# A change to a kernel

A Trainium2 kernel in Tile for eight cores. Each change is traced through the code before it is run; then its result is given, and at the end why.

## The inputs

From the reference program:

~~~python
kernel_name = 'mk_conv_seq_d2_conv_nchw64_120fea'
~~~

The reference program's inputs, by name, type and shape, before any split over the cores:

~~~text
x: bfloat16 [16, 64, 128, 128]
L0_conv_bias: bfloat16 [1, 64, 1, 1]
L0_conv_up_filter: bfloat16 [12, 12]
L0_conv_dn_filter: bfloat16 [12, 12]
L1_conv_ln1_w: bfloat16 [1, 64, 1, 1]
L1_conv_ln1_b: bfloat16 [1, 64, 1, 1]
L1_conv_pw1_w: bfloat16 [128, 64]
L1_conv_pw1_b: bfloat16 [128]
L1_conv_dw_w: bfloat16 [128, 1, 3, 3]
L1_conv_dw_b: bfloat16 [128]
L1_conv_sca_w: bfloat16 [64, 64]
L1_conv_sca_b: bfloat16 [64]
L1_conv_pw2_w: bfloat16 [64, 64]
L1_conv_pw2_b: bfloat16 [64]
L1_conv_ln2_w: bfloat16 [1, 64, 1, 1]
L1_conv_ln2_b: bfloat16 [1, 64, 1, 1]
L1_conv_pw3_w: bfloat16 [128, 64]
L1_conv_pw3_b: bfloat16 [128]
L1_conv_pw4_w: bfloat16 [64, 64]
L1_conv_pw4_b: bfloat16 [64]
L1_conv_beta1: bfloat16 [1, 64, 1, 1]
L1_conv_beta2: bfloat16 [1, 64, 1, 1]
~~~

## The kernel

This version passes the check below.

~~~python
import numpy as np
import ml_dtypes
import concourse.bass as bass
from concourse import mybir
from concourse.libnrt import PhysicalAddress, get_dma_mask_from_physical
from concourse.replica_groups import logical_to_physical_core_id
BF = mybir.dt.bfloat16
F32 = mybir.dt.float32
F16 = mybir.dt.float16
ACT = mybir.ActivationFunctionType
ALU = mybir.AluOpType
AX = mybir.AxisListType
SLOPE = 0.2
GAIN = float(np.float32(np.sqrt(2.0)))
EPS = 1e-6
HW = 128 * 128
def input_shard_spec():
    return {"x": (("core_a", "core_b", "hbm"), None, None, None)}
ZB = 12
def _consts():
    bf = ml_dtypes.bfloat16
    z = (np.arange(152)[None, :] == np.arange(128)[:, None] + ZB).astype(bf)
    pair = (np.arange(128)[:, None] % 64 == np.arange(128)[None, :] % 64).astype(np.float32)
    cmask = np.zeros((128, 9), np.float32)
    for hh in range(2):
        b = hh * 64
        row = 0 if hh == 0 else 2
        for d in range(3):
            cmask[b + 0, d * 3 + 0] = -1
            cmask[b + 1, d * 3 + 2] = -1
            cmask[b + 2, row * 3 + d] = -1
        cmask[b + 3, row * 3 + 0] = 1
        cmask[b + 4, row * 3 + 2] = 1
    indc = np.zeros((128, 4), np.float32)
    indr = np.zeros((128, 128), np.float32)
    for hh in range(2):
        b = hh * 64
        indc[b + 0] = [1, 0, 1, 0]
        indc[b + 1] = [0, 1, 0, 1]
        indr[b + 2] = 1
        indr[b + 3, 0] = 1
        indr[b + 4, 127] = 1
    return z, pair, cmask, indc.astype(bf), indr.astype(bf)
def kernel(tc, ins, outs):
    nc = tc.nc
    out = outs[0]
    x = ins["x"]
    z_c, pair_c, cmask_c, indc_c, indr_c = _consts()
    from contextlib import ExitStack
    es = ExitStack()
    with es:
        pool = lambda name, bufs: es.enter_context(tc.sbuf_pool(name=name, bufs=bufs))
        cst = pool("cst", 1)
        xin = pool("xin", 4)
        s1p = pool("s1p", 4)
        yp = pool("yp", 6)
        big = pool("big", 1)
        xpp = pool("xpp", 2)
        gp = pool("gp", 1)
        wk = pool("wk", 4)
        jk = pool("jk", 2)
        sm = pool("sm", 2)
        psp = es.enter_context(tc.psum_pool(name="psp", bufs=4))
        es.enter_context(tc.manual_schedule(engines={mybir.EngineType.PE}))
        def ps():
            return psp.tile([128, 1024], F32, name="pst")
        busy = {"A": 0.0, "V": 0.0}
        def spend(e, n):
            busy[e] += n * (0.83 if e == "A" else 1.04) + 60
        def pick(n):
            e = "A" if busy["A"] + n * 0.83 <= busy["V"] + n * 1.04 else "V"
            spend(e, n)
            return e
        def copy(dst, src, n):
            if pick(n) == "A":
                nc.scalar.activation(dst, src, ACT.Copy)
            else:
                nc.vector.tensor_copy(dst, src)
        def relu(dst, src, n):
            if pick(n) == "A":
                nc.scalar.activation(dst, src, ACT.Relu)
            else:
                nc.vector.tensor_scalar(out=dst, in0=src, scalar1=0.0, scalar2=None, op0=ALU.max)
        NCH = 4
        land = [nc.dram_tensor(f"land{s}", [NCH, 8, 2, 128, 1024], BF) for s in range(2)]
        XC = 16
        def load_x(s):
            res = []
            for ch in range(64 // XC):
                t = xin.tile([128, XC, 128], BF, name="xch")
                n = 4 if s == 0 and ch == 0 else XC
                for o in range(0, XC, n):
                    c0 = ch * XC + o
                    nc.sync.dma_start(t[:, o:o + n], x[s, c0:c0 + n].rearrange("c h w -> h c w"))
                    nc.gpsimd.tensor_tensor(out=t[:, o:o + n], in0=t[:, o:o + n],
                                            in1=biasb[:, c0:c0 + n, None].to_broadcast([128, n, 128]), op=ALU.add)
                res.append(t)
            return res
        def bcast(name, n, key, eng=nc.scalar):
            t = cst.tile([128, n], BF, name=name)
            eng.dma_start(t[:], bass.AP(ins[key], 0, [[0, 128], [1, n]]))
            return t
        def const(name, arr, dt, eng=nc.scalar):
            d = nc.inline_tensor(arr, name=name + "_d")
            t = cst.tile(list(arr.shape), dt, name=name)
            eng.dma_start(t[:], d[:])
            return t
        fu = bcast("fu", 144, "L0_conv_up_filter")
        Z = const("Z", z_c, BF)
        biasb = bcast("biasb", 64, "L0_conv_bias")
        fd = bcast("fd", 144, "L0_conv_dn_filter")
        identb = Z[:, ZB:ZB + 128]
        xsA = load_x(0)
        def factors(f, name, scale_u, scale_v):
            f3 = f[:].rearrange("p (a b) -> p a b", a=12)
            u = cst.tile([128, 14], F32, name=name + "u")
            v = cst.tile([128, 14], F32, name=name + "v")
            nc.gpsimd.memset(u[:], 0.0)
            nc.gpsimd.memset(v[:], 0.0)
            nc.vector.tensor_reduce(out=u[:, 1:13], in_=f3, axis=AX.X, op=ALU.add)
            s = cst.tile([128, 1], F32, name=name + "s")
            def rest():
                nc.vector.tensor_reduce(out=v[:, 1:13], in_=f3.rearrange("p a b -> p b a"), axis=AX.X, op=ALU.add)
                nc.vector.tensor_reduce(out=s[:], in_=u[:, 1:13], axis=AX.X, op=ALU.add)
                nc.vector.reciprocal(s[:], s[:])
                nc.vector.tensor_scalar(out=v[:], in0=v[:], scalar1=s[:], scalar2=scale_v, op0=ALU.mult, op1=ALU.mult)
                if scale_u != 1.0:
                    nc.vector.tensor_scalar(out=u[:], in0=u[:], scalar1=scale_u, scalar2=None, op0=ALU.mult)
            return u, v, rest
        def up_band(u, name):
            e0 = cst.tile([128, 7], F32, name=name + "e0")
            e1 = cst.tile([128, 6], F32, name=name + "e1")
            nc.vector.tensor_tensor(out=e0[:], in0=u[:, 0:13:2], in1=u[:, 1:14:2], op=ALU.add)
            nc.vector.tensor_tensor(out=e1[:], in0=u[:, 1:12:2], in1=u[:, 2:13:2], op=ALU.add)
            t = cst.tile([128, 256], BF, name=name)
            tv = t[:].rearrange("p (r a) -> p r a", a=2)
            for a, e, d0 in ((0, e0, 0), (1, e1, 1)):
                for k in range(7 - d0):
                    m = Z[:, ZB + d0 + k - 3:ZB + d0 + k - 3 + 128]
                    if k == 0:
                        nc.vector.tensor_scalar(out=tv[:, :, a], in0=m, scalar1=e[:, 0:1], scalar2=None, op0=ALU.mult)
                    else:
                        nc.vector.scalar_tensor_tensor(out=tv[:, :, a], in0=m, scalar=e[:, k:k + 1], in1=tv[:, :, a],
                                                       op0=ALU.mult, op1=ALU.add)
            return t
        def dn_band(u, name, eng=nc.vector):
            e = cst.tile([128, 13], F32, name=name + "e")
            eng.tensor_tensor(out=e[:], in0=u[:, 0:13], in1=u[:, 1:14], op=ALU.add)
            t = cst.tile([128, 70], BF, name=name)
            for k in range(13):
                c = ZB - 6 + k - 5
                m = Z[:, c:c + 139:2]
                if k == 0:
                    eng.tensor_scalar(out=t[:], in0=m, scalar1=e[:, 0:1], scalar2=None, op0=ALU.mult)
                else:
                    eng.scalar_tensor_tensor(out=t[:], in0=m, scalar=e[:, k:k + 1], in1=t[:], op0=ALU.mult, op1=ALU.add)
            return t
        def composite(A, D, scale, name):
            at = cst.tile([128, 256], BF, name=name + "at")
            pt = ps()
            for hi in range(2):
                nc.tensor.matmul(pt[:, hi * 128:(hi + 1) * 128], lhsT=A[:, hi * 128:(hi + 1) * 128], rhs=identb, start=True, stop=True)
            nc.scalar.activation(at[:], pt[:, 0:256], ACT.Copy)
            nc.tensor.matmul(pt[:, 512:579], lhsT=at[:, 0:128], rhs=D[:, 3:70], start=True, stop=False, skip_group_check=True)
            nc.tensor.matmul(pt[:, 573:640], lhsT=at[:, 128:256], rhs=D[:, 0:67], start=False, stop=True, skip_group_check=True)
            t = cst.tile([128, 128], BF, name=name)
            nc.scalar.activation(t[:], pt[:, 512:640], ACT.Copy, scale=scale)
            return t
        uu, uv, rest_u = factors(fu, "fu", 1.0, 1.0)
        Au = up_band(uu, "Au")
        rest_u()
        Av = up_band(uv, "Av")
        du, dv, rest_d = factors(fd, "fd", 0.5 * GAIN * (1.0 - SLOPE), 0.5)
        rest_d()
        Du = dn_band(du, "Du")
        Dv = dn_band(dv, "Dv")
        busy["V"] += 11000
        M = {}
        dwb = bcast("dwb", 1152, "L1_conv_dw_w", nc.sync)
        b1b = bcast("b1b", 128, "L1_conv_pw1_b", nc.sync)
        beta1b = bcast("beta1b", 64, "L1_conv_beta1", nc.sync)
        beta2b = bcast("beta2b", 64, "L1_conv_beta2", nc.sync)
        pair = const("pair", pair_c, F32, nc.sync)
        cmask = const("cmask", cmask_c, F32, nc.sync)
        indc = const("indc", indc_c, BF, nc.sync)
        indr = const("indr", indr_c, BF, nc.sync)
        vecs = cst.tile([128, 16], BF, name="vecs")
        keys64 = ["L1_conv_ln1_w", "L1_conv_ln1_b", "L1_conv_ln2_w", "L1_conv_ln2_b", "L1_conv_sca_b",
                  "L1_conv_pw2_b", "L1_conv_pw4_b", "L1_conv_beta1", "L1_conv_beta2"]
        for i, k in enumerate(keys64):
            for hh in range(2):
                nc.sync.dma_start(vecs[hh * 64:hh * 64 + 64, i:i + 1], bass.AP(ins[k], 0, [[1, 64], [1, 1]]))
        for j, k in enumerate(["L1_conv_dw_b", "L1_conv_pw3_b", "L1_conv_pw1_b"]):
            for hh in range(2):
                nc.sync.dma_start(vecs[hh * 64:hh * 64 + 64, 9 + 2 * j:11 + 2 * j], bass.AP(ins[k], 0, [[1, 64], [64, 2]]))
        dwp = cst.tile([128, 2, 9], BF, name="dwp")
        for hh in range(2):
            nc.sync.dma_start(dwp[hh * 64:hh * 64 + 64], bass.AP(ins["L1_conv_dw_w"], 0, [[9, 64], [576, 2], [1, 9]]))
        raws = {}
        for key, rows in (("pw1", 128), ("pw3", 128), ("pw2", 64), ("pw4", 64), ("sca", 64)):
            raw = cst.tile([rows, 2, 64], BF, name=key + "r")
            nc.sync.dma_start(raw[:], bass.AP(ins[f"L1_conv_{key}_w"], 0, [[64, rows], [0, 2], [1, 64]]))
            raws[key] = raw
        mhalf = cst.tile([128, 1], F32, name="mhalf")
        nc.gpsimd.memset(mhalf[:], -0.5)
        T3 = big.tile([128, 3, 66, 2, 64], BF, name="T3")
        for wj in range(3):
            nc.gpsimd.memset(T3[:, wj, 0, 0, :], 0.0)
            nc.gpsimd.memset(T3[:, wj, 65, 1, :], 0.0)
        P = {}
        def prep():
            vec = cst.tile([128, 16], F32, name="vec")
            nc.gpsimd.tensor_copy(vec[:, 0:15], vecs[:, 0:15])
            P["ln1w"], P["ln1b"], P["ln2w"], P["ln2b"], P["scab"], pw2b, pw4b, bt1, bt2 = [vec[:, i:i + 1] for i in range(9)]
            P["dwbias"], P["pw3b"], P["pw1b"] = vec[:, 9:11], vec[:, 11:13], vec[:, 13:15]
            dwsum = cst.tile([128, 2], F32, name="dwsum")
            nc.vector.tensor_reduce(out=dwsum[:], in_=dwp[:], axis=AX.X, op=ALU.add)
            P["dwsum"] = dwsum
            def wT(pt, o, key, rows):
                raw = raws[key]
                nc.tensor.matmul(pt[:, o:o + rows], lhsT=raw[:].rearrange("p a b -> p (a b)"), rhs=Z[0:rows, ZB:ZB + rows],
                                 start=True, stop=True)
            pt = ps()
            for o, key, rows in ((0, "pw1", 128), (128, "pw3", 128), (256, "pw2", 64), (320, "pw4", 64), (384, "sca", 64)):
                wT(pt, o, key, rows)
            wt = cst.tile([128, 448], F32, name="wt")
            nc.vector.tensor_copy(wt[:], pt[:, 0:448])
            w1T, w3T, w2T, w4T, scaT = wt[:, 0:128], wt[:, 128:256], wt[:, 256:320], wt[:, 320:384], wt[:, 384:448]
            P["w3T"] = w3T
            def dup(t, q, name, scale):
                d = cst.tile([128, 2, 64], F32, name=name)
                nc.gpsimd.tensor_scalar(out=d[:], in0=t[:, None, q * 64:q * 64 + 64].to_broadcast([128, 2, 64]), scalar1=scale,
                                        scalar2=None, op0=ALU.mult)
                return d
            P["w1d"] = [dup(w1T, q, f"w1d{q}", 0.5) for q in range(2)]
            P["w3d"] = [dup(w3T, q, f"w3d{q}", 0.5) for q in range(2)]
            P["scad"] = dup(scaT, 0, "scad", 1.0 / HW)
            Wb = cst.tile([128, 9, 128], F32, name="Wb")
            nc.gpsimd.tensor_tensor(out=Wb[:], in0=dwb[:].rearrange("p (o t) -> p t o", t=9),
                                    in1=w1T[:, None, :].to_broadcast([128, 9, 128]), op=ALU.mult)
            P["Wb"] = Wb
            tmp = cst.tile([128, 128, 9], F32, name="cftmp")
            nc.gpsimd.tensor_tensor(out=tmp[:], in0=dwb[:].rearrange("p (o t) -> p o t", t=9),
                                    in1=cmask[:, None, :].to_broadcast([128, 128, 9]), op=ALU.mult)
            CF = cst.tile([128, 128], F32, name="CF")
            nc.vector.tensor_reduce(out=CF[:], in_=tmp[:], axis=AX.X, op=ALU.add)
            P["CF"] = CF
            w2b = cst.tile([128, 64], F32, name="w2b")
            nc.gpsimd.tensor_tensor(out=w2b[:], in0=w2T, in1=beta1b[:], op=ALU.mult)
            w4b = cst.tile([128, 64], F16, name="w4b")
            nc.gpsimd.tensor_tensor(out=w4b[:], in0=w4T, in1=beta2b[:], op=ALU.mult)
            bias2 = cst.tile([128, 1], F32, name="bias2")
            nc.gpsimd.tensor_tensor(out=bias2[:], in0=pw2b, in1=bt1, op=ALU.mult)
            bias4 = cst.tile([128, 1], F32, name="bias4")
            nc.gpsimd.tensor_tensor(out=bias4[:], in0=pw4b, in1=bt2, op=ALU.mult)
            P["w2b"], P["w4b"], P["bias2"], P["bias4"] = w2b, w4b, bias2, bias4
        def l0(s, xs):
            S1, Y = {}, {}
            def s1(g):
                xb = xs[g // 4]
                pt = ps()
                for k in range(4):
                    nc.tensor.matmul(pt[:, k * 256:(k + 1) * 256], lhsT=xb[:, (g % 4) * 4 + k, :], rhs=Au[:], start=True, stop=True)
                t = s1p.tile([128, 4, 256], BF, name="s1t")
                copy(t[:].rearrange("p a b -> p (a b)"), pt[:], 1024)
                S1[g] = t
            def s2(g):
                t = S1.pop(g)
                Y[g] = []
                for k2 in range(2):
                    pt = ps()
                    for k in range(2):
                        for hi in range(2):
                            o = (k * 2 + hi) * 256
                            nc.tensor.matmul(pt[:, o:o + 256], lhsT=t[:, k2 * 2 + k, hi * 128:(hi + 1) * 128], rhs=Av[:], start=True, stop=True)
                    y = yp.tile([128, 2, 2, 256], BF, name="yt")
                    relu(y[:].rearrange("p a b c -> p (a b c)"), pt[:], 1024)
                    Y[g].append(y)
            def s3(g):
                ys = Y.pop(g)
                c0 = g * 4
                pt = ps()
                for k in range(4):
                    y = ys[k // 2]
                    for wj in range(2):
                        o = (wj * 4 + k) * 128
                        nc.tensor.matmul(pt[:, o:o + 67], lhsT=y[:, k % 2, 0, wj * 128:(wj + 1) * 128], rhs=Du[:, 3:70],
                                         start=True, stop=False, skip_group_check=True)
                        nc.tensor.matmul(pt[:, o + 61:o + 128], lhsT=y[:, k % 2, 1, wj * 128:(wj + 1) * 128], rhs=Du[:, 0:67],
                                         start=False, stop=True, skip_group_check=True)
                src = pt[:].rearrange("p (w c h e) -> p w h e c", c=4, w=2, h=2)
                for wj in range(2):
                    copy(T3[:, wj, 1:65, :, c0:c0 + 4].rearrange("p e h c -> p h e c"), src[:, wj], 512)
            def p3(g):
                c0 = g * 8
                pt = ps()
                for k in range(8):
                    nc.tensor.matmul(pt[:, k * 128:(k + 1) * 128], lhsT=xs[c0 // 16][:, (c0 + k) % 16, :], rhs=M["u"][:], start=True, stop=True)
                copy(T3[:, 2, 1:65, :, c0:c0 + 8].rearrange("p e h c -> p h e c"),
                     pt[:].rearrange("p (c h e) -> p h e c", c=8, h=2), 1024)
            for g in range(18):
                if g < 16:
                    s1(g)
                if s == 0 and g == 2:
                    M["u"] = composite(Au, Du, SLOPE / (1.0 - SLOPE), "Mu")
                    M["v"] = composite(Av, Dv, 1.0, "Mv")
                if 0 <= g - 1 < 16:
                    s2(g - 1)
                if g >= 2:
                    s3(g - 2)
                    if g % 2 == 1:
                        p3((g - 3) // 2)
                yield
        def step4(XP, st):
            for wj in range(3):
                nc.gpsimd.tensor_copy(T3[:, wj, 0, 1, :], T3[:, wj, 64, 0, :])
                nc.gpsimd.tensor_copy(T3[:, wj, 65, 0, :], T3[:, wj, 1, 1, :])
            for g in range(9):
                pt = ps()
                rows = range(1 + 8 * g, 9 + 8 * g) if g < 8 else (0, 65)
                for k, rr in enumerate(rows):
                    o = k * 128
                    lhs = [T3[:, wj, rr].rearrange("p h c -> p (h c)") for wj in range(3)]
                    nc.tensor.matmul(pt[:, o:o + 128], lhsT=lhs[2], rhs=M["v"][:], start=True, stop=False, skip_group_check=True)
                    nc.tensor.matmul(pt[:, o:o + 67], lhsT=lhs[0], rhs=Dv[:, 3:70], start=False, stop=False, skip_group_check=True)
                    nc.tensor.matmul(pt[:, o + 61:o + 128], lhsT=lhs[1], rhs=Dv[:, 0:67], start=False, stop=True, skip_group_check=True)
                if g < 8:
                    copy(XP[:, 1 + 8 * g:9 + 8 * g, :].rearrange("p a b -> p (a b)"), pt[:], 1024)
                    xi = XP[:, 1 + 8 * g:9 + 8 * g, :].rearrange("p a b -> p (a b)")
                    for k in range(2):
                        nc.vector.bn_stats(st[:, 2 * g + k, :], xi[:, k * 512:(k + 1) * 512])
                        spend("V", 512)
                else:
                    copy(XP[:, 0:66:65, :], pt[:, 0:256].rearrange("p (a b) -> p a b", a=2), 256)
                yield
        def rstd(me, scale):
            pt = ps()
            nc.tensor.matmul(pt[:, 0:2], lhsT=pair[:], rhs=me[:], start=True, stop=True)
            tot = sm.tile([128, 2], F32, name="tot")
            nc.vector.tensor_scalar(out=tot[:], in0=pt[:, 0:2], scalar1=0.5 * scale, scalar2=None, op0=ALU.mult)
            ve = sm.tile([128, 1], F32, name="ve")
            nm = sm.tile([128, 1], F32, name="nm")
            nc.vector.tensor_scalar(out=nm[:], in0=tot[:, 0:1], scalar1=-1.0, scalar2=None, op0=ALU.mult)
            nc.vector.scalar_tensor_tensor(out=ve[:], in0=tot[:, 0:1], scalar=nm[:], in1=tot[:, 1:2], op0=ALU.mult, op1=ALU.add)
            nc.vector.tensor_scalar(out=ve[:], in0=ve[:], scalar1=0.0, scalar2=EPS, op0=ALU.max, op1=ALU.add)
            rs = sm.tile([128, 1], F32, name="rs")
            nc.gpsimd.tensor_tensor(out=rs[:], in0=ve[:], in1=mhalf[:], op=ALU.pow)
            return nm, rs
        def affine(nm, rs, w, b):
            sc = sm.tile([128, 1], F32, name="sc")
            nc.vector.tensor_tensor(out=sc[:], in0=rs[:], in1=w, op=ALU.mult)
            t = sm.tile([128, 1], F32, name="tt")
            nc.vector.scalar_tensor_tensor(out=t[:], in0=nm[:], scalar=sc[:], in1=b, op0=ALU.mult, op1=ALU.add)
            return sc, t
        taps = [(0, 0)] + [(dy, dx) for dy in (-1, 0, 1) for dx in (-1, 0, 1) if (dy, dx) != (0, 0)]
        def l1(s, XP, st, emit):
            xint = XP[:, 1:65, :].rearrange("p a b -> p (a b)")
            mv = sm.tile([128, 2], F32, name="mv")
            nc.vector.bn_aggr(mv[:], st[:].rearrange("p a b -> p (a b)"))
            nc.vector.scalar_tensor_tensor(out=mv[:, 1:2], in0=mv[:, 0:1], scalar=mv[:, 0:1], in1=mv[:, 1:2], op0=ALU.mult, op1=ALU.add)
            nm, rs = rstd(mv, 1.0)
            sc, t1 = affine(nm, rs, P["ln1w"], P["ln1b"])
            Wc = sm.tile([128, 9, 128], F16, name="Wc")
            nc.vector.tensor_scalar(out=Wc[:], in0=P["Wb"][:], scalar1=sc[:], scalar2=None, op0=ALU.mult)
            t1r = sm.tile([128, 128], F32, name="t1r")
            nc.vector.tensor_copy(t1r[:], t1[:].to_broadcast([128, 128]))
            yield
            pt = ps()
            for q in range(2):
                nc.tensor.matmul(pt[:, q:q + 1], lhsT=P["w1d"][q][:].rearrange("p a b -> p (a b)"), rhs=t1[:], start=True, stop=True)
            for q in range(2):
                nc.tensor.matmul(pt[:, 512 + q * 64:512 + q * 64 + 64], lhsT=t1r[:], rhs=P["w1d"][q][:, 0, :], start=True, stop=True)
            cr = sm.tile([128, 128], F32, name="cr")
            nc.vector.tensor_tensor(out=cr[:], in0=pt[:, 512:640], in1=b1b[:], op=ALU.add)
            CW = sm.tile([128, 128], F16, name="CW")
            nc.vector.tensor_tensor(out=CW[:], in0=cr[:], in1=P["CF"][:], op=ALU.mult)
            biasg = sm.tile([128, 2], F32, name="biasg")
            nc.vector.tensor_tensor(out=biasg[:], in0=pt[:, 0:2], in1=P["pw1b"], op=ALU.add)
            nc.vector.tensor_tensor(out=biasg[:], in0=biasg[:], in1=P["dwsum"][:], op=ALU.mult)
            nc.vector.tensor_tensor(out=biasg[:], in0=biasg[:], in1=P["dwbias"], op=ALU.add)
            yield
            g = gp.tile([128, 16, 2, 256], BF, name="gt")
            gacc = sm.tile([128, 16], F32, name="gacc")
            for t in range(16):
                pt = ps()
                pv = pt[:].rearrange("p (h q r w) -> p h q r w", h=2, q=2, r=2)
                rows = [2 * t, 32 + 2 * t]
                for q in range(2):
                    for ti, (dy, dx) in enumerate(taps):
                        tap = (dy + 1) * 3 + dx + 1
                        wo, wi, n = (0, 0, 128) if dx == 0 else ((1, 0, 127) if dx < 0 else (0, 1, 127))
                        for hh in range(2):
                            for j in range(2):
                                r0 = rows[j] + 1 + dy
                                nc.tensor.matmul(pv[j * 64:j * 64 + 64, hh, q, :, wo:wo + n],
                                                 lhsT=Wc[hh * 64:hh * 64 + 64, tap, q * 64:q * 64 + 64],
                                                 rhs=XP[hh * 64:hh * 64 + 64, r0:r0 + 2, wi:wi + n],
                                                 start=(ti == 0), stop=False, skip_group_check=True)
                    for hh in range(2):
                        for j in range(2):
                            cw = CW[hh * 64:hh * 64 + 64, q * 64:q * 64 + 64]
                            nc.tensor.matmul(pv[j * 64:j * 64 + 64, hh, q, :, 0:128:127], lhsT=cw,
                                             rhs=indc[hh * 64:hh * 64 + 64, :].rearrange("p (a b) -> p a b", a=2),
                                             start=False, stop=True, skip_group_check=True)
                            edge = (hh == 0 and rows[j] == 0, hh == 1 and rows[j] + 1 == 63)
                            if any(edge):
                                nc.tensor.matmul(pv[j * 64:j * 64 + 64, hh, q, 0 if edge[0] else 1, :], lhsT=cw,
                                                 rhs=indr[hh * 64:hh * 64 + 64, :],
                                                 start=False, stop=True, skip_group_check=True)
                ta = wk.tile([128, 2, 256], BF, name="ta")
                p2 = pt[:].rearrange("p (h q n) -> p h q n", h=2, q=2)
                nc.scalar.activation(ta[:], p2[:, :, 0, :], ACT.Identity, bias=biasg[:, 0:1])
                nc.vector.scalar_tensor_tensor(out=g[:, t], in0=p2[:, :, 1, :], scalar=biasg[:, 1:2], in1=ta[:],
                                               op0=ALU.add, op1=ALU.mult, accum_out=gacc[:, t:t + 1])
                spend("A", 512)
                spend("V", 512)
                yield
            gs = sm.tile([128, 1], F32, name="gs")
            nc.vector.tensor_reduce(out=gs[:], in_=gacc[:], axis=AX.X, op=ALU.add)
            yield
            pt = ps()
            nc.tensor.matmul(pt[:, 0:1], lhsT=P["scad"][:].rearrange("p a b -> p (a b)"), rhs=gs[:], start=True, stop=True)
            wsc = sm.tile([128, 1], F32, name="wsc")
            nc.scalar.activation(wsc[:], pt[:, 0:1], ACT.Sigmoid, bias=P["scab"])
            W2 = sm.tile([128, 64], F16, name="W2")
            nc.vector.tensor_scalar(out=W2[:], in0=P["w2b"][:], scalar1=wsc[:], scalar2=None, op0=ALU.mult)
            yield
            def second(W, src, sets, fin):
                pt = ps()
                row1 = 32 + 2 * sets[0]
                if s == 1:
                    nc.tensor.matmul(pt[:, 512:1024], lhsT=identb, rhs=xint[:, row1 * 128:row1 * 128 + 512], start=True, stop=False,
                                     skip_group_check=True)
                for i, gt in enumerate(src):
                    for hh in range(2):
                        for j in range(2):
                            o = j * 512 + i * 256
                            nc.tensor.matmul(pt[hh * 64:hh * 64 + 64, o:o + 256], lhsT=W[j * 64:j * 64 + 64, :],
                                             rhs=gt[j * 64:j * 64 + 64, hh, :], start=not (s == 1 and j == 1), stop=True,
                                             skip_group_check=True)
                for j in range(2):
                    fin(j, 32 * j + 2 * sets[0], pt[:, j * 512:(j + 1) * 512], s == 1 and j == 1)
            X2 = xint
            acc = sm.tile([128, 2, 16], F32, name="acc")
            def fin2(j, row, p, added):
                k = row // 4
                xr = xint[:, row * 128:row * 128 + 512]
                junk = jk.tile([128, 512], BF, name="junk")
                if added:
                    nc.scalar.activation(xr, p, ACT.Identity, bias=P["bias2"][:], accum_out=acc[:, 0, k:k + 1])
                    nc.vector.scalar_tensor_tensor(out=junk[:], in0=xr, scalar=1.0, in1=xr, op0=ALU.mult, op1=ALU.mult,
                                                   accum_out=acc[:, 1, k:k + 1])
                else:
                    nc.vector.scalar_tensor_tensor(out=xr, in0=p, scalar=P["bias2"][:], in1=xr, op0=ALU.add, op1=ALU.add,
                                                   accum_out=acc[:, 0, k:k + 1])
                    nc.scalar.activation(junk[:], xr, ACT.Square, accum_out=acc[:, 1, k:k + 1])
                spend("A", 600)
                spend("V", 512)
            for t in range(0, 16, 2):
                second(W2, [g[:, t], g[:, t + 1]], [t, t + 1], fin2)
                yield
            me = sm.tile([128, 2], F32, name="me")
            nc.vector.tensor_reduce(out=me[:], in_=acc[:], axis=AX.X, op=ALU.add)
            yield
            nm, rs = rstd(me, 1.0 / 8192)
            sc, t2 = affine(nm, rs, P["ln2w"], P["ln2b"])
            W3 = sm.tile([128, 128], F16, name="W3")
            nc.vector.tensor_scalar(out=W3[:], in0=P["w3T"], scalar1=sc[:], scalar2=None, op0=ALU.mult)
            yield
            pt = ps()
            for q in range(2):
                nc.tensor.matmul(pt[:, q:q + 1], lhsT=P["w3d"][q][:].rearrange("p a b -> p (a b)"), rhs=t2[:], start=True, stop=True)
            b3 = sm.tile([128, 2], F32, name="b3")
            nc.vector.tensor_tensor(out=b3[:], in0=pt[:, 0:2], in1=P["pw3b"], op=ALU.add)
            yield
            def fin4(j, row, p, added):
                if added:
                    nc.scalar.activation(X2[:, row * 128:row * 128 + 512], p, ACT.Identity, bias=P["bias4"][:])
                    spend("A", 512)
                    return
                nc.vector.scalar_tensor_tensor(out=X2[:, row * 128:row * 128 + 512], in0=p, scalar=P["bias4"][:],
                                               in1=X2[:, row * 128:row * 128 + 512], op0=ALU.add, op1=ALU.add)
                spend("V", 512)
            prev = None
            def finish():
                t, gts = prev
                second(P["w4b"], gts, [t, t + 1], fin4)
                if t % 4 == 2:
                    emit(s, t // 4, XP)
            for t in range(0, 16, 2):
                gts = []
                for tt in (t, t + 1):
                    pt = ps()
                    rows = [2 * tt, 32 + 2 * tt]
                    for q in range(2):
                        for hh in range(2):
                            for j in range(2):
                                o = hh * 512 + q * 256
                                nc.tensor.matmul(pt[j * 64:j * 64 + 64, o:o + 256], lhsT=W3[hh * 64:hh * 64 + 64, q * 64:q * 64 + 64],
                                                 rhs=X2[hh * 64:hh * 64 + 64, rows[j] * 128:rows[j] * 128 + 256],
                                                 start=True, stop=True, skip_group_check=True)
                    p2 = pt[:].rearrange("p (h q n) -> p h q n", h=2, q=2)
                    ta = wk.tile([128, 2, 256], BF, name="ta")
                    nc.scalar.activation(ta[:], p2[:, :, 0, :], ACT.Identity, bias=b3[:, 0:1])
                    g2 = wk.tile([128, 2, 256], BF, name="g2")
                    nc.vector.scalar_tensor_tensor(out=g2[:], in0=p2[:, :, 1, :], scalar=b3[:, 1:2], in1=ta[:], op0=ALU.add, op1=ALU.mult)
                    spend("A", 512)
                    spend("V", 512)
                    gts.append(g2)
                if prev is not None:
                    finish()
                prev = (t, gts)
                yield
            finish()
            yield
        outv = out.rearrange("(r s) c (h j k e) w -> s k r j h c (e w)", s=2, h=2, j=2, k=NCH)
        def gather(cc, s, ch, XP, sem, lands, in_dram):
            src = XP[:, 1:65, :].rearrange("p (j k e) w -> p k j (e w)", j=2, k=NCH)[:, ch]
            whole = [lands[r][j] for r in range(1, 8) for j in range(2)]
            for arm in tc.SwitchCoreId([mybir.EngineType.Pool, mybir.EngineType.SP], n=128):
                rank = arm.logical % 8
                me = arm.pa.phys
                tgt = logical_to_physical_core_id(arm.logical - rank, arm.node_id_4, trn_type="TRN2")
                if rank == 0:
                    cc.wait_entry_barrier(synchronizes=whole)
                    for j in range(2):
                        nc.sync.dma_start(outv[s, ch, 0, j], src[:, j])
                    inc = 0
                    for r in range(1, 8):
                        peer = logical_to_physical_core_id(arm.logical - rank + r, arm.node_id_4, trn_type="TRN2")
                        inc += 2 * bin(get_dma_mask_from_physical(peer, me)).count("1")
                    cc.wait_inc(sem, inc, acquire=whole)
                    for r in range(1, 8):
                        for j in range(2):
                            d = lands[r][j]
                            nc.sync.dma_start(outv[s, ch, r, j], d.rearrange("(h c) n -> h c n", h=2) if r in in_dram else d)
                else:
                    pa = PhysicalAddress.from_phys(tgt, node_id=arm.node_id_4)
                    for j in range(2):
                        cc.remote_dma(lands[rank][j], src[:, j], remote_sem=sem, pid=pa.pnc, routing_id=pa.rid,
                                      dma_engine_mask=get_dma_mask_from_physical(me, tgt))
        def dram_lands(s, ch):
            return [[land[s][ch, r, j] for j in range(2)] for r in range(8)]
        def new_xp():
            return xpp.tile([128, 66, 128], BF, name="XP"), sm.tile([128, 16, 6], F32, name="bst")
        def run(gen, n=1):
            for _ in range(n):
                if next(gen, "end") == "end":
                    return False
            return True
        with tc.collective(replica_groups=[list(range(8))], shared_outs=[land[0][:]], sems=NCH, alternate_barrier_sems=True) as cc:
            a0 = l0(0, xsA)
            run(a0, 8)
            prep()
            run(a0, 99)
            XA, stA = new_xp()
            run(step4(XA, stA), 99)
            b0 = l0(1, load_x(1))
            XB, stB = new_xp()
            def bseq():
                yield from b0
                yield from step4(XB, stB)
            b = bseq()
            a1 = l1(0, XA, stA, lambda s, ch, XP: gather(cc, s, ch, XP, cc.sems[ch], dram_lands(s, ch), range(8)))
            run(b)
            run(a1)
            run(b)
            run(a1)
            for t in range(16):
                run(a1)
                run(b)
            run(a1)
            run(b)
            run(a1)
            run(b)
            for t in range(8):
                run(a1)
                run(b)
            run(b, 99)
            lands = {}
            b1 = l1(1, XB, stB, lambda s, ch, XP: gather(cc2, s, ch, XP, cc2.sems[ch], *lands[ch]))
            run(b1)
            run(a1)
            run(b1)
            run(a1)
            run(b1)
            run(a1)
            for t in range(15):
                run(b1)
                if t % 2 == 0:
                    run(a1)
            run(a1, 99)
        run(b1)
        run(b1)
        run(b1, 8)
        lt = big.tile([128, 12, 2048], BF, name="T3")
        lx = [xin.tile([128, XC, 128], BF, name="xch") for _ in range(4)]
        lg = gp.tile([128, 16, 2, 256], BF, name="gt")
        units = [lt[:, k] for k in range(12)] + [t[:].rearrange("p a b -> p (a b)") for t in lx]
        units += [lg[:].rearrange("p a b c -> p (a b c)").rearrange("p (u n) -> p u n", u=4)[:, k] for k in range(4)]
        dram = list(range(8))
        split = lambda u: [u[:, 0:1024], u[:, 1024:2048]]
        it = iter(units)
        lands[0] = dram_lands(1, 0), range(8)
        for ch in range(1, NCH):
            us = [None] + [next(it, None) for r in range(1, 8)]
            lands[ch] = [split(u) if u is not None else dram_lands(1, ch)[r] for r, u in enumerate(us)], [r for r in range(8) if us[r] is None]
        with tc.collective(replica_groups=[list(range(8))], shared_outs=[land[1][:], lt[:], lg[:]] + [t[:] for t in lx], sems=NCH, alternate_barrier_sems=True) as cc2:
            run(b1, 999)
~~~

## The check

Each version is built for the chip and then run in the instruction-level simulator with its race detector on. The run must end, and the outputs must be finite and agree with the reference within bounds. A version can fail by a data race, a semaphore race, a deadlock, NaN or inf, wrong values, a read of memory that it has not written, or a refusal by the build. The simulator fills memory that was never written with NaN and refuses most reads of bytes that still belong to an earlier tile. Tile gives a tile its slot at its first write; tiles of one tag take their slots in the order in which the code first writes them, while other ready work may be reordered; a deadlock over slots is found when the kernel is built.

## Change 1, to the kernel above

~~~diff
--- before.py
+++ after.py
@@ -56,7 +56,7 @@
         yp = pool("yp", 6)
         big = pool("big", 1)
         xpp = pool("xpp", 2)
-        gp = pool("gp", 1)
+        gp = pool("gp", 2)
         wk = pool("wk", 4)
         jk = pool("jk", 2)
         sm = pool("sm", 2)
@@ -82,7 +82,7 @@
             else:
                 nc.vector.tensor_scalar(out=dst, in0=src, scalar1=0.0, scalar2=None, op0=ALU.max)
         NCH = 4
-        land = [nc.dram_tensor(f"land{s}", [NCH, 8, 2, 128, 1024], BF) for s in range(2)]
+        land = [nc.dram_tensor(f"land{s}", [NCH, 8, 128, 2048], BF) for s in range(2)]
         XC = 16
         def load_x(s):
             res = []
@@ -325,11 +325,18 @@
                     nc.tensor.matmul(pt[:, o:o + 67], lhsT=lhs[0], rhs=Dv[:, 3:70], start=False, stop=False, skip_group_check=True)
                     nc.tensor.matmul(pt[:, o + 61:o + 128], lhsT=lhs[1], rhs=Dv[:, 0:67], start=False, stop=True, skip_group_check=True)
                 if g < 8:
-                    copy(XP[:, 1 + 8 * g:9 + 8 * g, :].rearrange("p a b -> p (a b)"), pt[:], 1024)
                     xi = XP[:, 1 + 8 * g:9 + 8 * g, :].rearrange("p a b -> p (a b)")
-                    for k in range(2):
-                        nc.vector.bn_stats(st[:, 2 * g + k, :], xi[:, k * 512:(k + 1) * 512])
-                        spend("V", 512)
+                    junk = jk.tile([128, 1024], BF, name="junk")
+                    if pick(1100) == "A":
+                        nc.scalar.activation(xi, pt[:], ACT.Copy, accum_out=st[:, 0, g:g + 1])
+                    else:
+                        nc.vector.tensor_scalar(out=xi, in0=pt[:], scalar1=1.0, scalar2=None, op0=ALU.mult, op1=ALU.add,
+                                                accum_out=st[:, 0, g:g + 1])
+                    if pick(1100) == "A":
+                        nc.scalar.activation(junk[:], xi, ACT.Square, accum_out=st[:, 1, g:g + 1])
+                    else:
+                        nc.vector.scalar_tensor_tensor(out=junk[:], in0=xi, scalar=1.0, in1=xi, op0=ALU.mult, op1=ALU.mult,
+                                                       accum_out=st[:, 1, g:g + 1])
                 else:
                     copy(XP[:, 0:66:65, :], pt[:, 0:256].rearrange("p (a b) -> p a b", a=2), 256)
                 yield
@@ -356,9 +363,8 @@
         def l1(s, XP, st, emit):
             xint = XP[:, 1:65, :].rearrange("p a b -> p (a b)")
             mv = sm.tile([128, 2], F32, name="mv")
-            nc.vector.bn_aggr(mv[:], st[:].rearrange("p a b -> p (a b)"))
-            nc.vector.scalar_tensor_tensor(out=mv[:, 1:2], in0=mv[:, 0:1], scalar=mv[:, 0:1], in1=mv[:, 1:2], op0=ALU.mult, op1=ALU.add)
-            nm, rs = rstd(mv, 1.0)
+            nc.vector.tensor_reduce(out=mv[:], in_=st[:], axis=AX.X, op=ALU.add)
+            nm, rs = rstd(mv, 1.0 / 8192)
             sc, t1 = affine(nm, rs, P["ln1w"], P["ln1b"])
             Wc = sm.tile([128, 9, 128], F16, name="Wc")
             nc.vector.tensor_scalar(out=Wc[:], in0=P["Wb"][:], scalar1=sc[:], scalar2=None, op0=ALU.mult)
@@ -425,9 +431,9 @@
             W2 = sm.tile([128, 64], F16, name="W2")
             nc.vector.tensor_scalar(out=W2[:], in0=P["w2b"][:], scalar1=wsc[:], scalar2=None, op0=ALU.mult)
             yield
-            def second(W, src, sets, fin):
+            def second(W, src, first, fin):
                 pt = ps()
-                row1 = 32 + 2 * sets[0]
+                row1 = first[1]
                 if s == 1:
                     nc.tensor.matmul(pt[:, 512:1024], lhsT=identb, rhs=xint[:, row1 * 128:row1 * 128 + 512], start=True, stop=False,
                                      skip_group_check=True)
@@ -439,25 +445,25 @@
                                              rhs=gt[j * 64:j * 64 + 64, hh, :], start=not (s == 1 and j == 1), stop=True,
                                              skip_group_check=True)
                 for j in range(2):
-                    fin(j, 32 * j + 2 * sets[0], pt[:, j * 512:(j + 1) * 512], s == 1 and j == 1)
+                    fin(j, first[j], pt[:, j * 512:(j + 1) * 512], s == 1 and j == 1)
             X2 = xint
             acc = sm.tile([128, 2, 16], F32, name="acc")
             def fin2(j, row, p, added):
                 k = row // 4
                 xr = xint[:, row * 128:row * 128 + 512]
-                junk = jk.tile([128, 512], BF, name="junk")
+                junk = jk.tile([128, 1024], BF, name="junk")
                 if added:
                     nc.scalar.activation(xr, p, ACT.Identity, bias=P["bias2"][:], accum_out=acc[:, 0, k:k + 1])
-                    nc.vector.scalar_tensor_tensor(out=junk[:], in0=xr, scalar=1.0, in1=xr, op0=ALU.mult, op1=ALU.mult,
+                    nc.vector.scalar_tensor_tensor(out=junk[:, 0:512], in0=xr, scalar=1.0, in1=xr, op0=ALU.mult, op1=ALU.mult,
                                                    accum_out=acc[:, 1, k:k + 1])
                 else:
                     nc.vector.scalar_tensor_tensor(out=xr, in0=p, scalar=P["bias2"][:], in1=xr, op0=ALU.add, op1=ALU.add,
                                                    accum_out=acc[:, 0, k:k + 1])
-                    nc.scalar.activation(junk[:], xr, ACT.Square, accum_out=acc[:, 1, k:k + 1])
+                    nc.scalar.activation(junk[:, 0:512], xr, ACT.Square, accum_out=acc[:, 1, k:k + 1])
                 spend("A", 600)
                 spend("V", 512)
             for t in range(0, 16, 2):
-                second(W2, [g[:, t], g[:, t + 1]], [t, t + 1], fin2)
+                second(W2, [g[:, t], g[:, t + 1]], [2 * t, 32 + 2 * t], fin2)
                 yield
             me = sm.tile([128, 2], F32, name="me")
             nc.vector.tensor_reduce(out=me[:], in_=acc[:], axis=AX.X, op=ALU.add)
@@ -484,14 +490,14 @@
             prev = None
             def finish():
                 t, gts = prev
-                second(P["w4b"], gts, [t, t + 1], fin4)
+                second(P["w4b"], gts, [4 * t, 4 * t + 4], fin4)
                 if t % 4 == 2:
                     emit(s, t // 4, XP)
             for t in range(0, 16, 2):
                 gts = []
                 for tt in (t, t + 1):
                     pt = ps()
-                    rows = [2 * tt, 32 + 2 * tt]
+                    rows = [4 * t + 2 * (tt - t), 4 * t + 4 + 2 * (tt - t)]
                     for q in range(2):
                         for hh in range(2):
                             for j in range(2):
@@ -513,36 +519,33 @@
                 yield
             finish()
             yield
-        outv = out.rearrange("(r s) c (h j k e) w -> s k r j h c (e w)", s=2, h=2, j=2, k=NCH)
+        outv = out.rearrange("(r s) c (h k e) w -> s k r h c (e w)", s=2, h=2, k=NCH)
         def gather(cc, s, ch, XP, sem, lands, in_dram):
-            src = XP[:, 1:65, :].rearrange("p (j k e) w -> p k j (e w)", j=2, k=NCH)[:, ch]
-            whole = [lands[r][j] for r in range(1, 8) for j in range(2)]
+            src = XP[:, 1:65, :].rearrange("p (k e) w -> p k (e w)", k=NCH)[:, ch]
+            whole = [lands[r] for r in range(1, 8)]
             for arm in tc.SwitchCoreId([mybir.EngineType.Pool, mybir.EngineType.SP], n=128):
                 rank = arm.logical % 8
                 me = arm.pa.phys
                 tgt = logical_to_physical_core_id(arm.logical - rank, arm.node_id_4, trn_type="TRN2")
                 if rank == 0:
                     cc.wait_entry_barrier(synchronizes=whole)
-                    for j in range(2):
-                        nc.sync.dma_start(outv[s, ch, 0, j], src[:, j])
+                    nc.sync.dma_start(outv[s, ch, 0], src)
                     inc = 0
                     for r in range(1, 8):
                         peer = logical_to_physical_core_id(arm.logical - rank + r, arm.node_id_4, trn_type="TRN2")
-                        inc += 2 * bin(get_dma_mask_from_physical(peer, me)).count("1")
+                        inc += bin(get_dma_mask_from_physical(peer, me)).count("1")
                     cc.wait_inc(sem, inc, acquire=whole)
                     for r in range(1, 8):
-                        for j in range(2):
-                            d = lands[r][j]
-                            nc.sync.dma_start(outv[s, ch, r, j], d.rearrange("(h c) n -> h c n", h=2) if r in in_dram else d)
+                        d = lands[r]
+                        nc.sync.dma_start(outv[s, ch, r], d.rearrange("(h c) n -> h c n", h=2) if r in in_dram else d)
                 else:
                     pa = PhysicalAddress.from_phys(tgt, node_id=arm.node_id_4)
-                    for j in range(2):
-                        cc.remote_dma(lands[rank][j], src[:, j], remote_sem=sem, pid=pa.pnc, routing_id=pa.rid,
-                                      dma_engine_mask=get_dma_mask_from_physical(me, tgt))
+                    cc.remote_dma(lands[rank], src, remote_sem=sem, pid=pa.pnc, routing_id=pa.rid,
+                                  dma_engine_mask=get_dma_mask_from_physical(me, tgt))
         def dram_lands(s, ch):
-            return [[land[s][ch, r, j] for j in range(2)] for r in range(8)]
+            return [land[s][ch, r] for r in range(8)]
         def new_xp():
-            return xpp.tile([128, 66, 128], BF, name="XP"), sm.tile([128, 16, 6], F32, name="bst")
+            return xpp.tile([128, 66, 128], BF, name="XP"), sm.tile([128, 2, 8], F32, name="bst")
         def run(gen, n=1):
             for _ in range(n):
                 if next(gen, "end") == "end":
@@ -568,27 +571,17 @@
             run(a1)
             for t in range(16):
                 run(a1)
-                run(b)
-            run(a1)
-            run(b)
-            run(a1)
-            run(b)
-            for t in range(8):
-                run(a1)
-                run(b)
+                run(b, 1 + t % 2)
             run(b, 99)
             lands = {}
             b1 = l1(1, XB, stB, lambda s, ch, XP: gather(cc2, s, ch, XP, cc2.sems[ch], *lands[ch]))
-            run(b1)
             run(a1)
             run(b1)
             run(a1)
             run(b1)
-            run(a1)
-            for t in range(15):
+            for t in range(16):
                 run(b1)
-                if t % 2 == 0:
-                    run(a1)
+                run(a1, 2 if t < 4 else 1)
             run(a1, 99)
         run(b1)
         run(b1)
@@ -598,12 +591,10 @@
         lg = gp.tile([128, 16, 2, 256], BF, name="gt")
         units = [lt[:, k] for k in range(12)] + [t[:].rearrange("p a b -> p (a b)") for t in lx]
         units += [lg[:].rearrange("p a b c -> p (a b c)").rearrange("p (u n) -> p u n", u=4)[:, k] for k in range(4)]
-        dram = list(range(8))
-        split = lambda u: [u[:, 0:1024], u[:, 1024:2048]]
         it = iter(units)
         lands[0] = dram_lands(1, 0), range(8)
         for ch in range(1, NCH):
             us = [None] + [next(it, None) for r in range(1, 8)]
-            lands[ch] = [split(u) if u is not None else dram_lands(1, ch)[r] for r, u in enumerate(us)], [r for r in range(8) if us[r] is None]
+            lands[ch] = [u if u is not None else dram_lands(1, ch)[r] for r, u in enumerate(us)], [r for r in range(8) if us[r] is None]
         with tc.collective(replica_groups=[list(range(8))], shared_outs=[land[1][:], lt[:], lg[:]] + [t[:] for t in lx], sems=NCH, alternate_barrier_sems=True) as cc2:
             run(b1, 999)
~~~

### Trace

1. The hunks, in order.
   - `gp` goes from 1 to 2 buffers (tag `gt`).
   - `land` becomes `[NCH, 8, 128, 2048]`.
   - `step4` drops `bn_stats` for two accumulating passes into `st`, with a 1024-wide `junk`.
   - `l1` drops `bn_aggr` for a `tensor_reduce`, and calls `rstd` with `1.0 / 8192`.
   - `second` takes the two first rows instead of `sets`.
   - `fin2` uses half of the wider `junk`.
   - The last phase walks rows `4 * t` and `4 * t + 4`.
   - `gather` sends one 2048-wide piece per rank, and `inc` loses its factor 2.
   - `bst` becomes `[128, 2, 8]`.
   - The interleaving of `a1`, `b` and `b1` changes.
   - `split` and `dram` go.

2. Space. `gp` grows by 16*2*256*2 = 16384 bytes per partition.
   - `xin` 16384, `s1p` 8192, `yp` 12288, `T3` 3*66*2*64*2 = 50688.
   - `xpp` 33792, `gp` 32768, `wk` 8192, `jk` 2*2048 = 4096.
   - `sm` is near 9.2 KB and `cst` near 24.2 KB (`Wb` and `cftmp` 4608 each, `dwb` 2304, `wt` 1792).
   
   The sum is about 199.8 KB. The Trainium skill's SBUF page gives about 208 KiB usable, 212992 bytes, which leaves about 13 KB. It fits.

3. Who holds the `gt` slots? The first writes come in the order `g` of `a1`, `g` of `b1`, `lg`. The first two take separate slots. `lg` needs the first slot back, whose last readers are the `fin2` matmuls of `a1`, all written before `lg`. While `b1` fills the second `g`, `a1` still reads the first, and they no longer share bytes. The order of first writes closes it.

4. Statistics. For g = 0, 4 and 7 the columns `st[:, 0, g:g + 1]` and `st[:, 1, g:g + 1]` are 0, 4 and 7 of 8. Either branch of each `pick` writes its column, so all 16 floats are written before `tensor_reduce(out=mv[:], in_=st[:], axis=AX.X`. This folds [128,2,8] to [128,2].
   
   One partition holds 64*128 = 8192 values, covered as 8*1024. `rstd` sums both halves through `pair` and multiplies by 0.5/8192, giving the mean and the mean square. `ve` then forms mean square minus squared mean. The old code made the second column a mean square by hand before `rstd(mv, 1.0)`, so the meaning agrees.

5. Are the new operands legal? `ACT.Copy` reads fp32 PSUM, writes bf16 SBUF and accumulates into fp32. The ScalarE tables page describes the accumulator output as fp32 sums along the free dimension, whichever table is read.
   
   The vector branch gives `scalar2=None, op0=ALU.mult, op1=ALU.add, accum_out=...`. With no second scalar, `op1` can only name the fold, a sum of `1.0 * pt`. The printed lines do not define that builder form, so a little doubt remains. It has one PSUM tensor input, and the accumulator is fp32. The squaring pass takes both inputs from the same SBUF bytes, so the same quadrant.

6. Does the square read `xi` too soon? Its input is the range just written, possibly by the other engine. Tile records that read after write and places the wait. The removed `bn_stats` had the same dependency through `xi`. `pt` has a single reader after its matmuls, so no second engine reads that bank. The dependency on `xi` closes it.

7. `junk` has one tag and one shape [128,1024] in both users. The row of 512 in `fin2` uses `junk[:, 0:512]`, and nothing reads `junk` back. Two slots suffice, since each is released after its single writer.

8. `second` with `W2`: t = 0 gives rows 0 and 32, t = 6 gives 12 and 44, t = 14 gives 28 and 60. `g[:, t]` was made from rows 2t and 32+2t and `g[:, t + 1]` from 2t+2 and 34+2t, so each bank holds four consecutive rows. `k = row // 4` runs 0..7 and 8..15, filling all of `acc`.

9. Last phase. For t = 0, tt = 0 reads rows 0,1 and 4,5; tt = 1 reads 2,3 and 6,7. In `second`, j = 0 collects rows 0..3 and j = 1 rows 4..7, matching `first` = [0, 4]. For t = 6 the rows are 24..31; for t = 14, 56..63. The seed for s = 1 uses `row1 = first[1]` = 4t+4, the very rows of bank j = 1. `finish` writes the previous block after the current one's reads, on disjoint rows.

10. Is a chunk complete at `emit`? `t % 4 == 2` fires at t = 2 with chunk 0, after rows 0..15; at t = 6 with chunk 1, rows 16..31; at t = 14 with chunk 3, rows 48..63. `src` with `(k e)`, k = 4, e = 16 covers exactly these 16*128 = 2048 elements, and `outv` puts them at image rows h*64 + 16k + e. No later phase writes those rows.

11. Counts in `gather`. Each peer now issues one `remote_dma`, and `inc` adds the mask's bit count once per peer. Formerly two DMAs matched the factor 2. One semaphore per chunk remains. Landing pieces are `u` of [128,2048] or `land[s][ch, r]`, the same shape. There are 20 units for 21 needs, so chunk 3, r = 7 falls to DRAM and is listed in `in_dram`, where the rearrange applies.

12. Schedule. `l1` has 40 yields: 2, 16 gates, 2, 8 `fin2`, 3, 8, 1.
    - `a1` reaches 2, then 18 after the first loop.
    - `b` reaches 2+24 = 26 and `run(b, 99)` ends it, before `b1` reads `stB` and `XB`.
    - Then `a1` goes to 20 and `b1` to 2; the 16 trips take `b1` to 18 and `a1` by 4*2+12 = 20 to 40.
    
    All emits of `a1` come inside `cc`. After it `b1` runs to 28, and its emits follow inside `cc2`, with `lands` filled.

13. Could slots deadlock? Tag `tt` is written in the order a-ln1, b-ln1, a-ln2 (trip 5), b-ln2. The third needs a-ln1 gone, read last at `a1` step 2; the fourth needs b-ln1, read last at `b1` step 2, so both close. `g2` has four slots: two of `prev` and two current of `a1`; `b1` starts `g2` only after `a1` has ended. `ta` is used up within its step. Every `pt` ends in its own step, so PE in code order never waits on later code.

14. Weighing. Row maps, counts, slots and lifetimes close. The riskiest new access is the accumulated column `st[:, 0, g:g + 1]` through `tensor_scalar`; the `tensor_reduce` over eight fully written columns with `1.0 / 8192` closes its arithmetic. The forecast is a pass.

Verdict before the run: it passes the check (chance of passing: 86 in 100).

### Result

The version passed the check.

## Why change 1 passed

A near version deadlocked:

~~~text
concourse.bass_interp.DeadlockException: Deadlock detected!
Tile gt_3723 (needed by I-3810, InstTensorScalarPtr from kernel.py::419) is waiting for a slot of tag 'gt' (without tag= or offset=, a tile's tag is its name) of pool 'gp' (bufs=1); all of that tag's slots are held by gt_1401.
Tile pst_4154 (needed by I-4155, InstMatmult from kernel.py::444) is waiting for a slot of tag 'pst' (without tag= or offset=, a tile's tag is its name) of pool 'psp' (bufs=4); all of that tag's slots are held by pst_3725, pst_3842, pst_3956, pst_4070.
If the tiles on a line above must be live at the same time, raise bufs= for their tag or give some of them another tag.
[cut]
~~~

From that version to this one:

~~~diff
--- before.py
+++ after.py
@@ -57,5 +57,5 @@
         big = pool("big", 1)
         xpp = pool("xpp", 2)
-        gp = pool("gp", 1)
+        gp = pool("gp", 2)
         wk = pool("wk", 4)
         jk = pool("jk", 2)
~~~

The easiest break is the overlap of `a1` and `b1` on tag `gt`. `b1` starts its gate loop while `a1` is still in `second(W2, [g[:, t], g[:, t + 1]]...`: the trip `run(b1)`, `run(a1, 2 if t < 4 else 1)` writes one gate of `b1`, then up to two `second` calls of `a1`. `gp = pool("gp", 2)` gives each `g` its own slot.

The near version has that line at 1. The message shows gt_3723 waiting on gt_1401, likely the `g` of `b1` and of `a1`. The four held PSUM tiles pst_3725, pst_3842, pst_3956 and pst_4070 are likely the gates of trips 1 to 4: the op that writes `g[:, t]` is their last reader and would release them. pst_4154 is likely the first `second` of trip 4. It needs a fifth PSUM slot, yet it is a read that must finish before gt_1401 frees. PE keeps code order, so the cycle closes.

Deciding rule, from the message and code: a slot's last reader must not depend on tiles that themselves wait for that slot.

The kernel before the change had `bufs` 1 safely, because its schedule finished all eight `second` calls of `a1` before `b1` began.

On a chip. No chip run of this version is shown, and a pass in the simulator leaves that open.

The trace in hindsight. The forecast was right. Step 3 decided it by giving the two `g` tiles separate slots, but it saw only shared bytes and never the deadlock through `pst` that one slot would cause. Step 13 closed its slots on "Every `pt` ends in its own step", whose conclusion, that PE never waits on later code, holds only because of that second `gt` slot.

Step 13's "a-ln2 (trip 5)" holds when trips are counted by the loop's `t` from 0: `a1` stands at 28 after t = 3, t = 4 ends at the yield after `me`, and `affine` for ln2 comes at t = 5, which is the sixth trip in the count from 1 used above.

Step 5 left the `scalar2=None` form with `op1` and `accum_out` as a doubt; `pick` chooses the branch while the kernel is built, so only if that branch was picked does the pass settle that the builder accepts it and that its values hold in the simulator.

To carry over. When a schedule change lets one generator start filling a tile while another still reads its predecessor of the same tag, check the slot count together with the PSUM tiles that the waiting writes hold, with PE taken in code order.
